# A change to a kernel

A Trainium2 kernel in raw Bass. Each change is traced through the code before it is run; then its result is given, and at the end why.

## The inputs

From the reference program:

~~~python
kernel_name = 'mk_dlrm_tower_d1_rec_r8_e1ff2c'
~~~

The reference program's inputs, by name, type and shape:

~~~text
r_bottom_mlp_out: float32 [512, 128]
ids: int32 [512, 27]
tbl_0: float32 [125000, 128]
tbl_1: float32 [12500, 128]
tbl_2: float32 [1000, 128]
tbl_3: float32 [1000, 128]
tbl_4: float32 [1250, 128]
tbl_5: float32 [1250, 128]
tbl_6: float32 [12500, 128]
tbl_7: float32 [12500, 128]
tbl_8: float32 [1250, 128]
tbl_9: float32 [12500, 128]
tbl_10: float32 [1000, 128]
tbl_11: float32 [1000, 128]
tbl_12: float32 [1000, 128]
tbl_13: float32 [12500, 128]
tbl_14: float32 [1000, 128]
tbl_15: float32 [1000, 128]
tbl_16: float32 [1250, 128]
tbl_17: float32 [1000, 128]
tbl_18: float32 [12500, 128]
tbl_19: float32 [1250, 128]
tbl_20: float32 [1000, 128]
tbl_21: float32 [1000, 128]
tbl_22: float32 [1250, 128]
tbl_23: float32 [12500, 128]
tbl_24: float32 [12500, 128]
tbl_25: float32 [1000, 128]
tbl_26: float32 [1000, 128]
W_top1: float32 [607, 512]
b_top1: float32 [512]
W_top2: float32 [512, 256]
b_top2: float32 [256]
W_top3: float32 [256, 1]
~~~

## The kernel

This version passes the check below.

~~~python
from contextlib import ExitStack
from itertools import combinations
import concourse.bass as bass
from concourse import mybir
F32 = mybir.dt.float32
F16 = mybir.dt.float16
I16 = mybir.dt.int16
F32R = mybir.dt.float32r
I32 = mybir.dt.int32
ALU = mybir.AluOpType
ACT = mybir.ActivationFunctionType
P = 128
QUAD = 32
PER_GRAM = P // QUAD
N_PAIRED = 10
N_SINGLE = 2
N_LONG = 1
WARM_UP = 72
TABLE_RING = 3
TABLE_K = 8
HALF = 4
QUARTER = 2
HOT_RING = 5
SPLIT_RING = 3
LONG_K = 10
ACT_SINGLE = ((7,), (7,), (3, 7))
ACT_PAIR = ((7,), (3, 7))
IN_FLIGHT = 2
ONE_HOT_ROWS = 2048
SIDE = 2
RUNS_A_GROUP = 2
FIRST_RUNS = 2
KEEP_WARM = 8
def pair_slots(feat):
    cols = feat - 1
    tiles = 3
    extra = cols - 2 * tiles * PER_GRAM
    short = [extra + 1 + tiles * (PER_GRAM - 1 - r) for r in range(PER_GRAM)]
    long = [cols + 1 - tiles * (PER_GRAM - r) for r in range(PER_GRAM)]
    free_row = [min(long[r] + tiles - 1, QUAD - 1 - (short[r] + tiles - 1)) for r in range(PER_GRAM)]
    free_row[-1] = QUAD - (short[-1] + tiles - 1)
    extra_row = free_row[-1] - extra
    assert extra >= 0 and cols < QUAD
    for r in range(PER_GRAM):
        assert free_row[r] >= long[r] + tiles - 1 and free_row[r] + short[r] + tiles - 1 <= QUAD - (r < PER_GRAM - 1)
    assert extra_row >= long[-1] + extra - 1
    return tiles, extra, short, long, free_row, extra_row
def plan_tables(vocab):
    least = min(vocab)
    assert least % TABLE_K == 0 and least * LONG_K // TABLE_K < ONE_HOT_ROWS
    small = [f for f in range(len(vocab)) if vocab[f] == least]
    longer = [f for f in range(len(vocab)) if vocab[f] * TABLE_K == least * LONG_K]
    def runs_without(one_hot):
        runs = []
        for f in range(len(vocab)):
            if f in one_hot:
                continue
            if runs and runs[-1][-1] == f - 1 and len(runs[-1]) < 4:
                runs[-1].append(f)
            else:
                runs.append([f])
        return runs
    choices = [(fs, long) for fs in combinations(small, N_SINGLE + N_PAIRED) for long in combinations(longer, N_LONG)]
    one_hot, long = min(choices, key=lambda c: len(runs_without(c[0] + c[1])))
    return one_hot[:N_SINGLE] + long + one_hot[N_SINGLE:], runs_without(one_hot + long)
def dlrm_tower_kernel(nc, bottom_t, ids, ids_t, tables, w1_ab, w1_tiles, w2, b2, w3, out):
    B, FEAT = ids.shape
    D = bottom_t.shape[0]
    N1, N2 = w2.shape
    CHUNKS = B // P
    COLS = FEAT - 1
    TILES, EXTRA, SHORT, LONG, FREE_ROW, EXTRA_ROW = pair_slots(FEAT)
    STAGE = EXTRA + TILES
    GROUPS = P // PER_GRAM
    BANKS = 4
    BANK = 512
    K1 = N1 // P
    loaded, without = plan_tables([t.shape[0] for t in tables])
    N_ALL = len(loaded)
    ALONE = N_SINGLE + N_LONG
    groups = [(n,) for n in range(ALONE)] + [(n, n + 1) for n in range(ALONE, N_ALL, 2)]
    FULL = len(groups)
    TP = tables[loaded[0]].shape[0] // TABLE_K
    TP16 = TP // 16 * 16
    blocks = [tables[loaded[of[0]]].shape[0] // TP for of in groups]
    quarters = [blocks[g] // QUARTER for g in range(FULL)]
    halves = [-(-blocks[g] // HALF) for g in range(FULL)]
    QUARTERS_BY = [sum(quarters[:g + 1]) for g in range(FULL)]
    HALVES_BY = [sum(halves[:g + 1]) for g in range(FULL)]
    half_quarters = [QUARTERS_BY[g] - quarters[g] + min((h + 1) * HALF // QUARTER, quarters[g])
                     for g in range(FULL) for h in range(halves[g])]
    act_blocks = [ACT_SINGLE[g] if g < ALONE else ACT_PAIR[(g - ALONE) % 2] for g in range(FULL)]
    ACT_HOT_BY = [sum(map(len, act_blocks[:g + 1])) for g in range(FULL)]
    DVE_HOT_BY = [sum(blocks[:g + 1]) - ACT_HOT_BY[g] for g in range(FULL)]
    PAIRS_BY = [sum(len(of) > 1 for of in groups[:g + 1]) for g in range(FULL)]
    LAST = CHUNKS - 1
    sizes = [[16, 16]] * CHUNKS
    gram_units = []
    for c in range(CHUNKS):
        for u, n in enumerate(sizes[c]):
            gram_units.append((c, sum(sizes[c][:u]), n, len(gram_units) % BANKS))
    UNITS_BY = [sum(len(sizes[b]) for b in range(c + 1)) for c in range(CHUNKS)]
    runs = [list(without) for c in range(CHUNKS)]
    end_run = runs[LAST].pop()
    runs[LAST] += [end_run[:-1], end_run[-1:]]
    RUNS = [len(runs[c]) for c in range(CHUNKS)]
    LATE_RUNS = [2 * (c == LAST) for c in range(CHUNKS)]
    early = [(c, i) for c in range(2) for i in range(RUNS[c])]
    early_in = [min(FIRST_RUNS + j // RUNS_A_GROUP, FULL - 1) for j in range(len(early))]
    assert RUNS[0] % 2 == 0 and sum(g == FULL - 1 for g in early_in) <= RUNS_A_GROUP
    slot = {f: i for i, f in enumerate(f for run in runs[0] for f in run)}
    pt_order = [(c, i) for c in range(CHUNKS) for i in range(RUNS[c])]
    with ExitStack() as ctx:
        def sb(name, shape, dt=F32):
            return ctx.enter_context(nc.sbuf_tensor(name, shape, dt))
        def ps(name, shape):
            return ctx.enter_context(nc.psum_tensor(name, shape, F32))
        def sem(name):
            return ctx.enter_context(nc.semaphore(name))
        ids_sb = sb("ids_sb", [P, CHUNKS * FEAT], I32)
        ids_b = sb("ids_b", [P, TABLE_RING, 2, B], I16)
        row_i = sb("row_i", [P, TABLE_K + LONG_K], I32)
        row_f = sb("row_f", [P, TABLE_K + LONG_K])
        tbl = sb("tbl", [P, TABLE_RING, 2 * TABLE_K, D])
        high = sb("high", [P, SPLIT_RING, 2, HALF, D], F32R)
        low = sb("low", [P, SPLIT_RING, 2, HALF, D], F32R)
        hot = sb("hot", [P, HOT_RING, QUARTER, 2, B], F32R)
        rows = sb("rows", [P, 2, len(slot), D])
        ET = sb("ET", [P, CHUNKS, P // SIDE, QUAD, SIDE])
        Z = sb("Z", [P, 2, 2 * STAGE, P])
        W1Z = sb("W1Z", [P, TILES, N1])
        W1A_B = sb("W1A_B", [P, 2, N1])
        W2S = sb("W2S", [P, K1, N2])
        W3S = sb("W3S", [P, N2])
        b2_sb = sb("b2_sb", [P, N2])
        ident = sb("ident", [P, P])
        ones = sb("ones", [1, P])
        warm = sb("warm", [P, P], F16)
        botT = sb("botT", [P, CHUNKS, P])
        H1T = sb("H1T", [P, K1, P])
        H2 = sb("H2", [P, N2])
        y = sb("y", [P, CHUNKS])
        pT = [ps(f"pT{i}", [P, BANK]) for i in range(2)]
        pG = ps("pG", [P, BANKS * BANK])
        pH = ps("pH", [P, K1 * P])
        pF = ps("pF", [P, N2])
        spare_use = (LAST, RUNS[LAST] - 2)
        pH_last = pT[pt_order.index(spare_use) % 2]
        pF_last = pT[1 - pt_order.index(spare_use) % 2][:, 0:N2]
        ids_in = sem("ids_in")
        tbl_in = [sem(f"tbl_in_{n}") for n in range(N_ALL)]
        ids_b_in = [sem(f"ids_b_in_{n}") for n in range(N_ALL)]
        tbl_half_in = sem("tbl_half_in")
        bot_in = sem("bot_in")
        w1ab_in = sem("w1ab_in")
        weights_in = sem("weights_in")
        w1z_in = sem("w1z_in")
        rows_in = [[sem(f"rows_in_{c}_{i}") for i in range(RUNS[c])] for c in range(CHUNKS)]
        ident_zero = sem("ident_zero")
        ident_done = sem("ident_done")
        row_i_done = sem("row_i_done")
        row_f_done = sem("row_f_done")
        high_done = sem("high_done")
        low_done = sem("low_done")
        hot_done = sem("hot_done")
        away_done = sem("away_done")
        hot_act_done = sem("hot_act_done")
        quarters_used = sem("quarters_used")
        first_looked_up = sem("first_looked_up")
        end_moved = sem("end_moved")
        lookup_moved = sem("lookup_moved")
        pads_done = sem("pads_done")
        w1ab_done = sem("w1ab_done")
        transposed = sem("transposed")
        et_act = sem("et_act")
        et_dve = sem("et_dve")
        grams = sem("grams")
        z_act = sem("z_act")
        z_dve = sem("z_dve")
        packed = [sem(f"packed_{c}") for c in range(CHUNKS)]
        packed_pool = sem("packed_pool")
        packed_act = sem("packed_act")
        warm_done = sem("warm_done")
        dense1 = sem("dense1")
        z_zeroed = sem("z_zeroed")
        ones_done = sem("ones_done")
        h1_done = sem("h1_done")
        dense2 = sem("dense2")
        h2_done = sem("h2_done")
        y_done = sem("y_done")
        out_done = sem("out_done")
        block = ctx.enter_context(nc.Block())
        def mover(i):
            return (et_dve, et_act)[i % 2]
        def moved_until(c, i):
            return sum(len(range(i % 2, RUNS[b], 2)) for b in range(c)) + i // 2 + 1
        def transposed_until(c, i):
            return sum(RUNS[:c]) + i + 1
        def units_of(c):
            return range(UNITS_BY[c] - len(sizes[c]), UNITS_BY[c])
        def unit_before(k):
            return k - BANKS if k >= BANKS else None
        def lookup_bank(g, m):
            at = (g % 2 * 2 + m) * BANK
            return pG[:, at:at + B]
        def table_blocks(g, ks):
            count = len(groups[g])
            if count == 1:
                return tbl[0:TP, g % TABLE_RING, ks, :]
            return tbl[0:TP, g % TABLE_RING, :, :].rearrange("p (m k) d -> p m k d", m=count)[:, :, ks, :]
        def half_blocks(part, g, h):
            count, slot_of = len(groups[g]), (HALVES_BY[g] - halves[g] + h) % SPLIT_RING
            n = min(HALF, blocks[g] - h * HALF)
            return part[0:TP, slot_of, 0, 0:n, :] if count == 1 else part[0:TP, slot_of, 0:count, 0:n, :]
        def hot_block(g, k):
            q = (QUARTERS_BY[g] - quarters[g] + k // QUARTER) % HOT_RING
            return hot[0:TP, q, k % QUARTER, 0:len(groups[g]), :]
        def row_number(g, k):
            return row_f[0:TP, TABLE_K * (blocks[g] > TABLE_K) + k:TABLE_K * (blocks[g] > TABLE_K) + k + 1]
        def wait_half_free(eng, g, h):
            before = HALVES_BY[g] - halves[g] + h - SPLIT_RING
            if before >= 0:
                eng.wait_ge(quarters_used, half_quarters[before])
        def wait_hot_free(eng, g, k):
            before = QUARTERS_BY[g] - quarters[g] + k // QUARTER - HOT_RING
            if before >= 0:
                eng.wait_ge(quarters_used, before + 1)
        def pack(eng, c, r):
            n = SHORT[r] + TILES - 1
            return eng.dma_start(Z[QUAD * r + FREE_ROW[r]:QUAD * r + FREE_ROW[r] + n, c % 2, STAGE + EXTRA:2 * STAGE, :],
                                 Z[QUAD * r:QUAD * r + n, c % 2, EXTRA:STAGE, :])
        def pack_extra(eng, c):
            at = P - QUAD
            return eng.dma_start(Z[at + EXTRA_ROW:at + EXTRA_ROW + EXTRA, c % 2, STAGE + EXTRA:STAGE + 2 * EXTRA, :],
                                 Z[at:at + EXTRA, c % 2, 0:EXTRA, :])
        @block.sync
        def _(sp):
            sp.dma_start(ids_sb[:, :], ids.rearrange("(p c) f -> p (c f)", c=CHUNKS)).then_inc(ids_in, 16)
            for g, members in enumerate(groups):
                if g >= TABLE_RING:
                    sp.wait_ge(hot_done, DVE_HOT_BY[g - TABLE_RING])
                    sp.wait_ge(away_done, ACT_HOT_BY[g - TABLE_RING])
                    sp.wait_ge(low_done, HALVES_BY[g - TABLE_RING])
                for m, n in enumerate(members):
                    f = loaded[n]
                    sp.dma_start(ids_b[:, g % TABLE_RING, m, :], ids_t[f:f + 1, :].to_broadcast([P, B])
                                 ).then_inc(ids_b_in[n], 16)
                for m, n in enumerate(members):
                    if g < TABLE_RING and n >= IN_FLIGHT:
                        sp.wait_ge(tbl_in[n - IN_FLIGHT], 32)
                    t = tables[loaded[n]].rearrange("(p k) d -> p k d", k=blocks[g])
                    for ks in ((slice(0, HALF), slice(HALF, TABLE_K)) if n == 0 else (slice(0, blocks[g]),)):
                        landed = tbl_half_in if ks.stop < TABLE_K else tbl_in[n]
                        to = slice(m * TABLE_K + ks.start, m * TABLE_K + ks.stop)
                        sp.dma_start(tbl[0:TP16, g % TABLE_RING, to, :], t[0:TP16, ks, :]).then_inc(landed, 16)
                        sp.dma_start(tbl[TP16:TP, g % TABLE_RING, to, :], t[TP16:TP, ks, :]).then_inc(landed, 16)
            sp.dma_start(W1A_B[:, :, :], w1_ab).then_inc(w1ab_in, 16)
            sp.dma_start(botT[:, :, :], bottom_t.rearrange("d (c p) -> d c p", c=CHUNKS)).then_inc(bot_in, 16)
            sp.dma_start(W1Z[:, :, :], w1_tiles).then_inc(w1z_in, 16)
            sp.dma_start(b2_sb[:, :], b2.rearrange("(a n) -> a n", a=1).to_broadcast([P, N2])).then_inc(weights_in, 16)
            sp.dma_start(W2S[:, :, :], w2.rearrange("(k p) n -> p k n", p=P)).then_inc(weights_in, 16)
            sp.dma_start(W3S[:, :], w3.rearrange("n a -> a n").to_broadcast([P, N2])).then_inc(weights_in, 16)
            for c in range(CHUNKS):
                sp.wait_ge(z_dve, UNITS_BY[c])
                sp.wait_ge(z_act, UNITS_BY[c])
                for r in range(PER_GRAM if 0 < c < LAST else PER_GRAM // 2):
                    pack(sp, c, r).then_inc(packed[c], 16)
                if 0 < c < LAST:
                    pack_extra(sp, c).then_inc(packed[c], 16)
                if c == 0:
                    pack(sp, c, PER_GRAM // 2).then_inc(packed[c], 16)
            sp.wait_ge(y_done, CHUNKS)
            sp.dma_start(out.rearrange("(p c) a -> p (c a)", c=CHUNKS), y[:, :]).then_inc(out_done, 16)
            sp.wait_ge(out_done, 16)
        @block.gpsimd
        def _(pool):
            pool.wait_ge(ident_zero, 1)
            pool.affine_select(out=ident[:, :], in_=ident[:, :], compare_op=ALU.not_equal, fill=1.0,
                               base=0, pattern=[[-1, P]], channel_multiplier=1).then_inc(ident_done, 1)
            pool.iota(row_i[:, 0:TABLE_K], pattern=[[1, TABLE_K]], base=0, channel_multiplier=TABLE_K).then_inc(row_i_done, 1)
            pool.iota(row_i[:, TABLE_K:], pattern=[[1, LONG_K]], base=0, channel_multiplier=LONG_K).then_inc(row_i_done, 1)
            pool.wait_ge(ids_in, 16)
            for c in range(CHUNKS):
                for i, run in enumerate(runs[c]):
                    if c >= 2:
                        pool.wait_ge(transposed, transposed_until(c - 2, max(
                            j for j, before in enumerate(runs[c - 2]) if set(before) & set(run))))
                    for f in run:
                        pool.indirect_dma_start(
                            out=rows[:, c % 2, slot[f], :], out_offset=None, in_=tables[f][:, :],
                            in_offset=bass.IndirectOffsetOnAxis(ap=ids_sb[:, c * FEAT + f:c * FEAT + f + 1], axis=0),
                        ).then_inc(rows_in[c][i], 16)
            pool.wait_ge(z_dve, UNITS_BY[LAST])
            pool.wait_ge(z_act, UNITS_BY[LAST])
            pack(pool, LAST, PER_GRAM - 1).then_inc(packed_pool, 16)
        def move_run(engine_copy, eng, c, i):
            eng.wait_ge(transposed, transposed_until(c, i))
            f0, n = runs[c][i][0], len(runs[c][i])
            engine_copy(ET[:, c, :, f0:f0 + n, :].rearrange("d q f a -> d f q a"),
                        pT[pt_order.index((c, i)) % 2][:, 0:n * P].rearrange("d (f q a) -> d f q a", q=P // SIDE, a=SIDE)
                        ).then_inc(mover(i), 1)
        def move_gram(engine_copy, eng, k, half, moved):
            c, g0, count, bank = gram_units[k]
            eng.wait_ge(grams, k + 1)
            if c >= 2 and g0 == 0:
                eng.wait_ge(dense1, c - 1)
            at = g0 * PER_GRAM
            for s in (2 * half, 2 * half + 1):
                for r in range(PER_GRAM):
                    n = TILES + EXTRA * (r == PER_GRAM - 1)
                    by = LONG[r] - SHORT[r]
                    at_col = bank * BANK + SHORT[r] + TILES - n - 1
                    corner = pG[QUAD * s:QUAD * s + COLS, at_col:at_col + 1]
                    to = Z[QUAD * r:QUAD * r + COLS, c % 2, :, at:at + count * PER_GRAM
                           ].rearrange("m (g t) (j s a) -> m g t j s a", g=2, s=PER_GRAM, a=SIDE)
                    of = bass.AP(tensor=corner.tensor, offset=corner.offset,
                                 ap=[corner.ap[0], [by, 2], [1, n], [SIDE * QUAD, count // SIDE], [QUAD, SIDE]])
                    last = engine_copy(to[:, :, STAGE - n:STAGE, :, s, :], of)
            last.then_inc(moved, 1)
        @block.scalar
        def _(act):
            def make_high(g, h):
                wait_half_free(act, g, h)
                for n in groups[g]:
                    act.wait_ge(tbl_half_in if n == 0 and h == 0 else tbl_in[n], 32)
                ks = slice(h * HALF, min((h + 1) * HALF, blocks[g]))
                nc.scalar.copy(half_blocks(high, g, h), table_blocks(g, ks)).then_inc(high_done, 1)
            def one_hot_blocks(g, ks):
                for n in groups[g]:
                    act.wait_ge(ids_b_in[n], 16)
                if g == 0:
                    act.wait_ge(row_f_done, 1)
                for k in ks:
                    made = ACT_HOT_BY[g] - len(act_blocks[g]) + act_blocks[g].index(k)
                    wait_hot_free(act, g, k)
                    nc.scalar.activation(hot_block(g, k), ids_b[0:TP, g % TABLE_RING, 0:len(groups[g]), :], ACT.Abs, scale=-1.0,
                                         bias=row_number(g, k)).then_inc(away_done, 1)
                    act.wait_ge(away_done, made + 1)
                    nc.scalar.activation(hot_block(g, k), hot_block(g, k), ACT.Relu, scale=-1.0, bias=1.0).then_inc(hot_act_done, 1)
            def move_lookup(g):
                for m, n in enumerate(groups[g]):
                    if n == N_ALL - 1:
                        continue
                    if m + 1 < len(groups[g]):
                        act.wait_ge(first_looked_up, PAIRS_BY[g])
                    else:
                        act.wait_ge(quarters_used, QUARTERS_BY[g])
                    nc.scalar.copy(ET[:, :, :, loaded[n], :].rearrange("d c q a -> d (c q) a"),
                                   lookup_bank(g, m).rearrange("d (q a) -> d q a", a=SIDE)).then_inc(lookup_moved, 1)
            def zero_pads():
                nc.scalar.memzero(ET[:, :, :, FEAT:QUAD, :].rearrange("d c q f a -> d (c q) (f a)")).then_inc(pads_done, 1)
            zero_pads()
            make_high(0, 0)
            make_high(0, 1)
            one_hot_blocks(0, act_blocks[0])
            for g in range(FULL):
                if g + 1 < FULL:
                    make_high(g + 1, 0)
                if g:
                    move_lookup(g - 1)
                if g + 1 < FULL:
                    one_hot_blocks(g + 1, [k for k in act_blocks[g + 1] if k < HALF])
                    for h in range(1, halves[g + 1]):
                        make_high(g + 1, h)
                    one_hot_blocks(g + 1, [k for k in act_blocks[g + 1] if k >= HALF])
                for j, (c, i) in enumerate(early):
                    if i % 2 == 1 and early_in[j] == g:
                        move_run(nc.scalar.copy, act, c, i)
            move_lookup(FULL - 1)
            def relu_h1(c):
                act.wait_ge(dense1, c + 1)
                half = K1 // 2
                for k in (0, half):
                    src = pH[:, k * P:(k + half) * P]
                    if c == LAST and k == half:
                        act.wait_ge(dense1, c + 2)
                        src = pH_last[:, 0:half * P]
                    nc.scalar.activation(H1T[:, k:k + half, :].rearrange("n k p -> n (k p)"),
                                         src, ACT.Relu).then_inc(h1_done, 1)
            def runs_of(c, first, end):
                for i in range(first, end):
                    if i % 2 == 1:
                        move_run(nc.scalar.copy, act, c, i)
            act.wait_ge(z_zeroed, 1)
            act.wait_ge(ones_done, 1)
            first, second = units_of(0)
            move_gram(nc.scalar.copy, act, first, 1, z_act)
            move_gram(nc.scalar.copy, act, second, 1, z_act)
            act.wait_ge(z_dve, UNITS_BY[0])
            act.wait_ge(z_act, UNITS_BY[0])
            pack(nc.scalar, 0, PER_GRAM - 1).then_inc(packed[0], 16)
            pack_extra(nc.scalar, 0).then_inc(packed[0], 16)
            first, second = units_of(1)
            move_gram(nc.scalar.copy, act, first, 1, z_act)
            move_gram(nc.scalar.copy, act, second, 1, z_act)
            move_run(nc.scalar.copy, act, 2, 1)
            relu_h1(0)
            runs_of(2, 2, RUNS[2])
            first, second = units_of(2)
            move_gram(nc.scalar.copy, act, first, 1, z_act)
            relu_h1(1)
            move_gram(nc.scalar.copy, act, second, 1, z_act)
            runs_of(3, 0, RUNS[3])
            for k in units_of(LAST):
                move_gram(nc.scalar.copy, act, k, 1, z_act)
            act.wait_ge(z_dve, UNITS_BY[LAST])
            act.wait_ge(z_act, UNITS_BY[LAST])
            pack(nc.scalar, LAST, PER_GRAM // 2).then_inc(packed_act, 16)
            pack_extra(nc.scalar, LAST).then_inc(packed_act, 16)
            relu_h1(LAST)
        @block.vector
        def _(dve):
            nc.vector.memset(ident[:, :], 0.0).then_inc(ident_zero, 1)
            nc.vector.memset(warm[:, :], 0.0).then_inc(warm_done, 1)
            nc.vector.memset(Z[:, :, :, :], 0.0).then_inc(z_zeroed, 1)
            dve.wait_ge(row_i_done, 2)
            nc.vector.tensor_copy(row_f[:, :], row_i[:, :]).then_inc(row_f_done, 1)
            dve.wait_ge(z_zeroed, 1)
            nc.vector.memset(Z[0:QUAD, :, 2 * STAGE - 1, :], 1.0).then_inc(ones_done, 1)
            nc.vector.memset(ones[:, :], 1.0).then_inc(ones_done, 1)
            dve.wait_ge(row_f_done, 1)
            def prepare(g):
                for n in groups[g]:
                    dve.wait_ge(ids_b_in[n], 16)
                for k in range(blocks[g]):
                    if k not in act_blocks[g]:
                        wait_hot_free(dve, g, k)
                        nc.vector.tensor_scalar(hot_block(g, k), ids_b[0:TP, g % TABLE_RING, 0:len(groups[g]), :],
                                                row_number(g, k), None, ALU.is_equal).then_inc(hot_done, 1)
                    if k % HALF == 1:
                        h = k // HALF
                        ks = slice(h * HALF, min((h + 1) * HALF, blocks[g]))
                        wait_half_free(dve, g, h)
                        dve.wait_ge(high_done, HALVES_BY[g] - halves[g] + h + 1)
                        nc.vector.tensor_tensor(half_blocks(low, g, h), table_blocks(g, ks), half_blocks(high, g, h),
                                                ALU.subtract).then_inc(low_done, 1)
            for g in range(FULL):
                prepare(g)
                for j, (c, i) in enumerate(early):
                    if i % 2 == 0 and early_in[j] == g - 1:
                        move_run(nc.vector.tensor_copy, dve, c, i)
            dve.wait_ge(w1ab_in, 16)
            nc.vector.tensor_tensor(W1A_B[:, 0, :], W1A_B[:, 0, :], W1A_B[:, 1, :], ALU.add).then_inc(w1ab_done, 1)
            for j, (c, i) in enumerate(early):
                if i % 2 == 0 and early_in[j] == FULL - 1:
                    move_run(nc.vector.tensor_copy, dve, c, i)
            dve.wait_ge(quarters_used, QUARTERS_BY[FULL - 1])
            for cs in (slice(0, 1), slice(1, CHUNKS)):
                nc.vector.tensor_copy(ET[:, cs, :, loaded[-1], :].rearrange("d c q a -> d (c q) a"),
                                      lookup_bank(FULL - 1, 1)[:, cs.start * P:cs.stop * P].rearrange("d (q a) -> d q a", a=SIDE)
                                      ).then_inc(end_moved, 1)
            def dense3(c):
                dve.wait_ge(dense2, c + 1)
                if c == 0:
                    dve.wait_ge(weights_in, 3 * 16)
                if c:
                    dve.wait_ge(y_done, c)
                h2 = pF_last
                if c < LAST:
                    nc.vector.tensor_tensor(H2[:, :], pF[:, :], b2_sb[:, :], ALU.add).then_inc(h2_done, 1)
                    dve.wait_ge(h2_done, c + 1)
                    h2 = H2
                nc.vector.scalar_tensor_tensor(out=H2[:, :], in0=h2[:, :], scalar=0.0, in1=W3S[:, :],
                                               op0=ALU.max, op1=ALU.mult, accum_out=y[:, c:c + 1]).then_inc(y_done, 1)
            def runs_of(c, first, end):
                for i in range(first, end):
                    if i % 2 == 0:
                        move_run(nc.vector.tensor_copy, dve, c, i)
            first, second = units_of(0)
            move_gram(nc.vector.tensor_copy, dve, first, 0, z_dve)
            move_gram(nc.vector.tensor_copy, dve, second, 0, z_dve)
            first, second = units_of(1)
            move_gram(nc.vector.tensor_copy, dve, first, 0, z_dve)
            move_run(nc.vector.tensor_copy, dve, 2, 0)
            move_gram(nc.vector.tensor_copy, dve, second, 0, z_dve)
            runs_of(2, 1, RUNS[2])
            dense3(0)
            first, second = units_of(2)
            move_gram(nc.vector.tensor_copy, dve, first, 0, z_dve)
            move_run(nc.vector.tensor_copy, dve, 3, 0)
            move_gram(nc.vector.tensor_copy, dve, second, 0, z_dve)
            runs_of(3, 1, RUNS[3] - LATE_RUNS[3])
            dense3(1)
            runs_of(3, RUNS[3] - LATE_RUNS[3], RUNS[3])
            for k in units_of(LAST):
                move_gram(nc.vector.tensor_copy, dve, k, 0, z_dve)
            dve.wait_ge(dense1, LAST)
            for k in (0, K1 // 2):
                nc.vector.tensor_scalar(H1T[:, k:k + K1 // 2, :].rearrange("n k p -> n (k p)"), pH[:, k * P:(k + K1 // 2) * P],
                                        0.0, None, ALU.max).then_inc(h1_done, 1)
            dense3(LAST - 1)
            dense3(LAST)
        @block.tensor
        def _(pe):
            def free_pt(use):
                k = pt_order.index(use)
                if k >= 2:
                    before = pt_order[k - 2]
                    pe.wait_ge(mover(before[1]), moved_until(*before))
                return pT[k % 2]
            def transpose_run(c, i):
                pe.wait_ge(rows_in[c][i], 16 * len(runs[c][i]))
                bank = free_pt((c, i))
                for x, f in enumerate(runs[c][i]):
                    last = nc.tensor.transpose(bank[:, x * P:(x + 1) * P], rows[:, c % 2, slot[f], :], ident[:, :])
                last.then_inc(transposed, 1)
            def dense_layer2(c):
                if c == 0:
                    pe.wait_ge(weights_in, 3 * 16)
                if 0 < c < LAST:
                    pe.wait_ge(h2_done, c)
                for k in range(K1):
                    if k % (K1 // 2) == 0:
                        pe.wait_ge(h1_done, 2 * c + k // (K1 // 2) + 1)
                    last = nc.tensor.matmul((pF if c < LAST else pF_last)[:, :], H1T[:, k, :], W2S[:, k, :],
                                            start=k == 0 and c < LAST, stop=k == K1 - 1)
                last.then_inc(dense2, 1)
            pe.wait_ge(warm_done, 1)
            for x in range(WARM_UP):
                nc.tensor.matmul(pF[:, 0:P], warm[:, :], warm[:, :], start=True, stop=True)
            def look_up(g):
                if g >= 2:
                    pe.wait_ge(lookup_moved, groups[g - 2][-1] + 1)
                members = range(len(groups[g]))
                def products(part, m, ks):
                    for k in ks:
                        h = k // HALF
                        if part is high:
                            if k % HALF == 0 and m == 0:
                                pe.wait_ge(high_done, HALVES_BY[g] - halves[g] + h + 1)
                            if m == 0 and k in act_blocks[g]:
                                pe.wait_ge(hot_act_done, ACT_HOT_BY[g] - len(act_blocks[g]) + act_blocks[g].index(k) + 1)
                            elif m == 0:
                                pe.wait_ge(hot_done, DVE_HOT_BY[g] - sum(j >= k and j not in act_blocks[g] for j in range(blocks[g])) + 1)
                        elif k % HALF == 0 and m == 0:
                            pe.wait_ge(low_done, HALVES_BY[g] - halves[g] + h + 1)
                        weights = half_blocks(part, g, h)
                        done = nc.tensor.matmul(lookup_bank(g, m), weights[:, m, k % HALF, :] if len(members) > 1 else weights[:, k % HALF, :],
                                                hot_block(g, k)[:, m, :], start=part is high and k == 0,
                                                stop=part is low and k == blocks[g] - 1)
                    return done
                for first in range(0, blocks[g] - QUARTER, QUARTER):
                    ks = range(first, first + QUARTER)
                    for m in members:
                        products(high, m, ks)
                    for m in members:
                        done = products(low, m, ks)
                    done.then_inc(quarters_used, 1)
                    if g == FULL - 1 and first == QUARTER:
                        transpose_early(g)
                ks = range(blocks[g] - QUARTER, blocks[g])
                for m in members:
                    products(high, m, ks)
                    done = products(low, m, ks)
                    done.then_inc(quarters_used if m == members[-1] else first_looked_up, 1)
            def transpose_early(g):
                for j, (c, i) in enumerate(early):
                    if early_in[j] == g:
                        transpose_run(c, i)
            pe.wait_ge(ident_done, 1)
            for g in range(FULL):
                look_up(g)
                if g < FULL - 1:
                    transpose_early(g)
            def dense_layer1(c, weights, acts, units=range(K1), first=False, last=False):
                for k in units:
                    bank, at, clears = pH, k, k == 0
                    if c == LAST and k >= K1 // 2:
                        bank, at, clears = pH_last, k - K1 // 2, k == K1 // 2
                    done = nc.tensor.matmul(bank[:, at * P:(at + 1) * P], weights[:, k * P:(k + 1) * P], acts,
                                            start=first and clears, stop=last, skip_group_check=True)
                return done
            def dense_layer1_bottom(c, units=range(K1)):
                if c:
                    pe.wait_ge(h1_done, 2 * c)
                else:
                    pe.wait_ge(bot_in, 16)
                    pe.wait_ge(w1ab_done, 1)
                if c == LAST and K1 - 1 in units:
                    pe.wait_ge(mover(spare_use[1]), moved_until(*spare_use))
                dense_layer1(c, W1A_B[:, 0, :], botT[:, c, :], units, first=True)
            def wait_banks(k):
                if unit_before(k) is not None:
                    pe.wait_ge(z_dve, unit_before(k) + 1)
                    pe.wait_ge(z_act, unit_before(k) + 1)
            def keep_warm(k):
                wait_banks(k)
                at = gram_units[k][3] * BANK
                for x in range(KEEP_WARM):
                    nc.tensor.matmul(pG[:, at:at + P], warm[:, :], warm[:, :], start=True, stop=True)
            def gram_unit(k):
                c, g0, count, bank = gram_units[k]
                wait_banks(k)
                for j in range(count):
                    q0 = (g0 + j) // SIDE * PER_GRAM
                    four = ET[:, c, q0:q0 + PER_GRAM, :, (g0 + j) % SIDE]
                    at = bank * BANK + j * QUAD
                    for s in range(PER_GRAM):
                        last = nc.tensor.matmul(pG[QUAD * s:QUAD * s + COLS, at:at + COLS], four[:, s, 0:COLS], four[:, s, 1:FEAT],
                                                start=True, stop=True, tile_position=(0, QUAD * s))
                last.then_inc(grams, 1)
            def pair_tile(c, t, units=range(K1)):
                return dense_layer1(c, W1Z[:, t, :], Z[:, c % 2, STAGE + EXTRA + t, :], units, last=t == TILES - 1)
            def wait_packed(c):
                if c < LAST:
                    pe.wait_ge(packed[c], 16 * (PER_GRAM + 1))
                else:
                    pe.wait_ge(packed[c], 16 * (PER_GRAM // 2))
                    pe.wait_ge(packed_act, 2 * 16)
                    pe.wait_ge(packed_pool, 16)
            def wait_runs(c):
                for i in range(RUNS[c] - 2, RUNS[c]):
                    pe.wait_ge(mover(i), moved_until(c, i))
            def pairs(c, tiles=range(TILES)):
                for t in tiles:
                    done = pair_tile(c, t)
                if TILES - 1 in tiles:
                    done.then_inc(dense1, 1)
            def stay_busy():
                for x in range(KEEP_WARM):
                    nc.tensor.matmul(pF[:, 0:P], warm[:, :], warm[:, :], start=True, stop=True)
            pe.wait_ge(pads_done, 1)
            pe.wait_ge(lookup_moved, N_ALL - 1)
            pe.wait_ge(end_moved, 1)
            wait_runs(0)
            first, second = units_of(0)
            gram_unit(first)
            dense_layer1_bottom(0)
            gram_unit(second)
            pe.wait_ge(end_moved, 2)
            wait_runs(1)
            first, second = units_of(1)
            gram_unit(first)
            transpose_run(2, 0)
            gram_unit(second)
            transpose_run(2, 1)
            stay_busy()
            pe.wait_ge(ones_done, 1)
            pe.wait_ge(w1z_in, 16)
            wait_packed(0)
            pairs(0)
            transpose_run(2, 2)
            transpose_run(2, 3)
            dense_layer2(0)
            dense_layer1_bottom(1)
            for i in range(4, RUNS[2]):
                transpose_run(2, i)
            first, second = units_of(2)
            keep_warm(first)
            wait_runs(2)
            gram_unit(first)
            wait_packed(1)
            pairs(1)
            transpose_run(3, 0)
            gram_unit(second)
            transpose_run(3, 1)
            dense_layer2(1)
            dense_layer1_bottom(2)
            for i in range(2, RUNS[3]):
                transpose_run(3, i)
            first, second = units_of(3)
            keep_warm(first)
            wait_runs(3)
            gram_unit(first)
            wait_packed(2)
            pairs(2, [0])
            gram_unit(second)
            pairs(2, range(1, TILES))
            pe.wait_ge(ones_done, 2)
            nc.tensor.matmul(pF_last[:, :], ones[0:1, :], b2_sb[0:1, :], start=True, stop=False)
            dense_layer1_bottom(3)
            dense_layer2(2)
            wait_packed(3)
            for units in (range(K1 // 2), range(K1 // 2, K1)):
                for t in range(TILES):
                    done = pair_tile(3, t, units)
                done.then_inc(dense1, 1)
            dense_layer2(3)
def kernel(**inputs):
    import numpy as np
    import concourse.bacc as bacc
    from concourse.bass_utils import run_bass_kernel_spmd
    n_tables = sum(name.startswith("tbl_") for name in inputs)
    tables = [np.ascontiguousarray(inputs[f"tbl_{i}"]) for i in range(n_tables)]
    bottom = np.asarray(inputs["r_bottom_mlp_out"])
    ids = np.ascontiguousarray(inputs["ids"])
    w1 = np.asarray(inputs["W_top1"])
    w2 = np.ascontiguousarray(inputs["W_top2"])
    n_ids, feat = ids.shape
    d, n1 = bottom.shape[1], w1.shape[1]
    chunks = n_ids // P
    pair_rows = feat * (feat - 1) // 2
    tiles, extra, short, long, free_row, extra_row = pair_slots(feat)
    w1_tiles = np.zeros((P, tiles, n1), w1.dtype)
    def put(f, row, t):
        at = d + f * (f - 1) // 2
        w1_tiles[row:row + f, t] = w1[at:at + f]
    for r in range(PER_GRAM):
        for t in range(tiles):
            put(long[r] + t, QUAD * r, t)
            put(short[r] + t, QUAD * r + free_row[r], t)
    for t in range(extra):
        put(t + 1, P - QUAD + extra_row, t)
    w1_tiles[QUAD - 1, tiles - 1] = np.asarray(inputs["b_top1"])
    w1_ab = np.ascontiguousarray(np.stack([w1[0:d], w1[d + pair_rows:d + pair_rows + d]], axis=1))
    def by_chunk(a):
        return np.ascontiguousarray(a.reshape(P, chunks, -1).transpose(2, 1, 0).reshape(-1, n_ids))
    nc = bacc.Bacc("TRN2", target_bir_lowering=False, num_devices=1)
    arrays = {}
    def given(name, a):
        arrays[f"in_{name}"] = a
        return nc.dram_tensor(f"in_{name}", a.shape, mybir.dt.from_np(a.dtype), kind="ExternalInput").ap()
    out = nc.dram_tensor("out_y", (n_ids, 1), F32, kind="ExternalOutput").ap()
    dlrm_tower_kernel(nc, given("bottom_t", by_chunk(bottom)), given("ids", ids), given("ids_t", by_chunk(ids).view(np.int16)[:, ::2].copy()),
                      [given(f"tbl_{i}", t) for i, t in enumerate(tables)],
                      given("w1_ab", w1_ab), given("w1_tiles", w1_tiles), given("W_top2", w2),
                      given("b_top2", np.ascontiguousarray(inputs["b_top2"])),
                      given("W_top3", np.ascontiguousarray(inputs["W_top3"])), out)
    r = run_bass_kernel_spmd(nc, [arrays], core_ids=[0])
    return r.results[0]["out_y"]
~~~

## The check

Each version is built for the chip and then run in the instruction-level simulator with its race detector on. The run must end, and the outputs must be finite and agree with the reference within bounds. A version can fail by a data race, a semaphore race, a deadlock, NaN or inf, wrong values, a read of memory that it has not written, or a refusal by the build. The simulator fills memory that was never written with NaN and refuses most reads of bytes that still belong to an earlier tile.

## Change 1, to the kernel above

~~~diff
--- before.py
+++ after.py
@@ -28,6 +28,7 @@
 IN_FLIGHT = 2
 ONE_HOT_ROWS = 2048
 SIDE = 2
+TOGETHER = 2
 RUNS_A_GROUP = 2
 FIRST_RUNS = 2
 KEEP_WARM = 8
@@ -98,7 +99,7 @@
     gram_units = []
     for c in range(CHUNKS):
         for u, n in enumerate(sizes[c]):
-            gram_units.append((c, sum(sizes[c][:u]), n, len(gram_units) % BANKS))
+            gram_units.append((c, sum(sizes[c][:u]), n, u * 2))
     UNITS_BY = [sum(len(sizes[b]) for b in range(c + 1)) for c in range(CHUNKS)]
     runs = [list(without) for c in range(CHUNKS)]
     end_run = runs[LAST].pop()
@@ -199,7 +200,7 @@
         def units_of(c):
             return range(UNITS_BY[c] - len(sizes[c]), UNITS_BY[c])
         def unit_before(k):
-            return k - BANKS if k >= BANKS else None
+            return k - 2 if k >= 2 else None
         def lookup_bank(g, m):
             at = (g % 2 * 2 + m) * BANK
             return pG[:, at:at + B]
@@ -309,12 +310,12 @@
                 for r in range(PER_GRAM):
                     n = TILES + EXTRA * (r == PER_GRAM - 1)
                     by = LONG[r] - SHORT[r]
-                    at_col = bank * BANK + SHORT[r] + TILES - n - 1
+                    at_col = bank * BANK + COLS * (s % TOGETHER) + SHORT[r] + TILES - n - 1
                     corner = pG[QUAD * s:QUAD * s + COLS, at_col:at_col + 1]
                     to = Z[QUAD * r:QUAD * r + COLS, c % 2, :, at:at + count * PER_GRAM
                            ].rearrange("m (g t) (j s a) -> m g t j s a", g=2, s=PER_GRAM, a=SIDE)
                     of = bass.AP(tensor=corner.tensor, offset=corner.offset,
-                                 ap=[corner.ap[0], [by, 2], [1, n], [SIDE * QUAD, count // SIDE], [QUAD, SIDE]])
+                                 ap=[corner.ap[0], [by, 2], [1, n], [SIDE * QUAD * TOGETHER, count // SIDE], [QUAD * TOGETHER, SIDE]])
                     last = engine_copy(to[:, :, STAGE - n:STAGE, :, s, :], of)
             last.then_inc(moved, 1)
         @block.scalar
@@ -594,9 +595,12 @@
                 for j in range(count):
                     q0 = (g0 + j) // SIDE * PER_GRAM
                     four = ET[:, c, q0:q0 + PER_GRAM, :, (g0 + j) % SIDE]
-                    at = bank * BANK + j * QUAD
-                    for s in range(PER_GRAM):
-                        last = nc.tensor.matmul(pG[QUAD * s:QUAD * s + COLS, at:at + COLS], four[:, s, 0:COLS], four[:, s, 1:FEAT],
+                    at = bank * BANK + j * QUAD * TOGETHER
+                    rows_out = QUAD * (TOGETHER - 1) + COLS
+                    for s in range(0, PER_GRAM, TOGETHER):
+                        some = four[:, s:s + TOGETHER]
+                        last = nc.tensor.matmul(pG[QUAD * s:QUAD * s + rows_out, at:at + TOGETHER * COLS],
+                                                some.rearrange("d s f -> d (s f)")[:, 0:rows_out], some[:, :, 1:FEAT],
                                                 start=True, stop=True, tile_position=(0, QUAD * s))
                 last.then_inc(grams, 1)
             def pair_tile(c, t, units=range(K1)):
@@ -626,8 +630,8 @@
             first, second = units_of(0)
             gram_unit(first)
             dense_layer1_bottom(0)
+            pe.wait_ge(end_moved, 2)
             gram_unit(second)
-            pe.wait_ge(end_moved, 2)
             wait_runs(1)
             first, second = units_of(1)
             gram_unit(first)
~~~

### Trace

1. Hunks, in order.
 - `TOGETHER = 2`: new constant.
 - `gram_units` bank: `len(gram_units) % BANKS` becomes `u * 2`, so pG banks 0 or 2.
 - `unit_before`: distance 4 becomes 2, which changes the wait values on z_dve and z_act.
 - `move_gram`: the column offset gains `COLS * (s % TOGETHER)`. The unit strides double, so reads reach over two banks of pG.
 - `gram_unit`: two matmuls per j instead of four, with wider stationary, moving and output operands. ET and pG are touched.
 - `pe.wait_ge(end_moved, 2)` moves ahead of `gram_unit(second)` of chunk 0.

2. Sizes. `pair_slots` needs 24 <= COLS < 32, and FEAT = 27 serves as the sample: COLS 26, EXTRA 2, SHORT = [12,9,6,3], LONG = [15,18,21,24]. CHUNKS is 4, since `B // P` is 512 // 128, and `sizes` gives two units of 16 per chunk. There are therefore eight units, 0 to 7. Even ones get bank 0, odd ones bank 2.

3. Footprint of one unit: `at = bank * BANK + j * QUAD * TOGETHER`, so j = 0 starts at column 0, j = 7 at 448, j = 8 at 512 and j = 15 at 960. Each output is 2*26 = 52 columns wide. Does any matmul straddle a 512-column bank? 448+52 = 500, and 512 is itself a start, so no. Even with COLS = 31, 62 fits in 64. Unit 0 covers banks 0 and 1, unit 1 banks 2 and 3 (up to 1024+960+52 = 2036 of 2048). This stays inside pG.

4. Matmul operands. `four = ET[:, c, q0:q0 + PER_GRAM, :, a]` has strides 64 for s and 2 for f (32 of them). `"d s f -> d (s f)"` merges because 64 = 32*2. Columns 0:58 are sample s features 0..31, then sample s+1 features 0..25. The moving operand `some[:, :, 1:FEAT]` is [128,2,26], or 52 columns, matching the output width. The output is 58 partitions from 0 or 64. A 58-column tile rounds to 64, and `tile_position=(0, QUAD * s)` is 0 or 64, equal to the output's start partition, as the Trainium skill's TensorE page requires. The output is flat while the moving operand has two free dims. The element counts agree, and the printed lines do not show a stricter shape check.

5. Which blocks hold the wanted grams? Sample s sits at rows 0..25, columns 0..25 of the pair. Sample s+1 sits at rows 32..57, columns 26..51. The off-diagonal blocks are cross products nobody reads. The mover takes `pG[QUAD * s:QUAD * s + COLS, ...]` with `COLS * (s % TOGETHER)`, so s = 1 reads partition 32 and column +26, and s = 3 reads partition 96 and column +26. Both agree.

6. Mover columns for r = 0: n = 3, by = 3, offset 12+3-3-1 = 11, reach 11..16. For r = 3: n = 5, by = 21, offset 0, last 0+21+4 = 25. All lie inside a 26-wide block, so the neighbouring block is not touched.

7. Mover unit strides. The destination splits (j s a) with SIDE = 2, so unit index j = 2*j' + a. The PSUM column is 64*(2j'+a) = 128*j' + 64*a. The new steps are `SIDE * QUAD * TOGETHER` = 128 and `QUAD * TOGETHER` = 64. They are right at j' = 0, 3 and 7 (960 for a = 1). The number of dims is the same as before, and the two inner ones still merge (128 = 2*64).

8. One read now covers two banks of the same partition. Is that legal for VectorE and ScalarE? The Trainium skill's page of advanced details states that TRN2 allows reading multiple PSUM banks with a single instruction. Partition step and dtype do not change. The builder's own opinion is not printed.

9. New bytes read: the stationary now includes features 27..31 of sample s. Who writes them? `zero_pads` clears `ET[:, :, :, FEAT:QUAD, :]` over all chunks, and PE does `pe.wait_ge(pads_done, 1)` before the first gram. Rows 26..31 of the output are finite and unread. The features themselves remain covered by lookup_moved, end_moved and wait_runs.

10. Accumulate bits. Every gram matmul has start=True and stop=True. A clear over the bank and two quadrants wipes only bits, not data, and nothing accumulates in pG during this stage. Earlier j's values survive.

11. First use of the banks after the lookups. groups holds 3 singles and 5 pairs, FULL = 8. The last group g = 7 uses banks 2 and 3. Bank 3, member 1, is read by VectorE in two copies that increment end_moved. All other lookup banks are read by ScalarE, covered by `lookup_moved >= 12`. Unit 0 writes banks 0 and 1 after end_moved >= 1, while the second copy may still be reading bank 3: distinct banks. Unit 1 writes banks 2 and 3. Would it collide with that second copy? The moved `end_moved >= 2` now stands directly before `gram_unit(second)`. That closes it, and VectorE increments end_moved before it waits on any gram, so no cycle arises.

12. Reuse. Unit k waits z_dve and z_act >= k-1, that is, units 0..k-2 were moved by both engines. Unit 2 overwrites banks 0 and 1 once unit 0 is out. Unit 3 overwrites 2 and 3 once both counts reach 2. Unit 7 needs 6. Each counter rises once per unit on one in-order engine, at the last copy. `last.then_inc(moved, 1)` follows earlier copies; the Trainium skill calls ScalarE and VectorE queues strict FIFO, and the structure of this increment is unchanged.

13. `keep_warm(4)` writes bank 0 after z >= 3, so unit 2 is out; `keep_warm(6)` after z >= 5. Both write 128 columns in bank 0, which the following gram unit overwrites on the same engine where it is read. Sound.

14. Do tighter waits make a cycle?
 - Unit 2 needs unit 0 moved: needs grams >= 1, z_zeroed and ones_done, all earlier.
 - Unit 3 needs unit 1 moved: DVE and ACT reach it without depending on later PE work (ACT's pack waits on z counts only after it).
 - Unit 4 needs unit 2 moved: before move_run(2,0) on DVE, and before anything blocking on ACT.
 - Unit 5 needs unit 3: on DVE behind move_run(2,0), whose transpose PE issued before unit 3.
 - Unit 6 needs unit 4: the movers wait dense1 >= 1, from pairs(0), issued earlier.
 - Unit 7 needs unit 5: on DVE behind move_run(3,0), transposed before unit 5; on ACT behind relu_h1(1), which needs dense1 >= 2 from pairs(1), issued before unit 5. PE has moreover passed `wait_packed(2)`, which already implies six units moved.
 No cycle.

15. Concurrent access. DVE reads quadrants 0 and 1, ACT quadrants 2 and 3, still by `half`. The PSUM page allows different quadrants of one bank together. PE works in the opposite pair of banks. All matmuls use row tile 0, so no two row tiles meet in a bank.

16. Weighing. No wrong index, missing wait or cycle was found. The riskiest new access is unit 1's write into bank 3 against the final lookup copy, closed by the moved `pe.wait_ge(end_moved, 2)`; next is the two-bank mover read. What remains is a builder check on operand shapes. A pass is forecast.

Verdict before the run: it passes the check (chance of passing: 86 in 100).

### Result

The version passed the check. It also gave the right result on a Trainium2 chip.

## Why change 1 passed

A near version failed with a data race:

~~~text
PsumBankConflict: PSUM bank conflict (core 0): PE WRITE(pG) and the earlier DVE READ(pG) both use PSUM bank 5, partitions 0-31, and nothing orders them: the earlier instruction is DVE instruction #87 and engine PE is only synchronized with DVE instructions through #86.
Prior Instruction I-796 : DVE TensorCopy out=[dt.float32@ET_set+4148:[[16384, 128], [64, 192], [1, 2]]] in=[dt.float32@pG_set+1664:[[2048, 128], [1, 384]]]  update:S[end_moved]++1
[cut]
~~~

From that version to this one:

~~~diff
--- before.py
+++ after.py
@@ -631,6 +631,6 @@
             gram_unit(first)
             dense_layer1_bottom(0)
+            pe.wait_ge(end_moved, 2)
             gram_unit(second)
-            pe.wait_ge(end_moved, 2)
             wait_runs(1)
             first, second = units_of(1)
~~~

The delicate place is the first write of unit 1. With bank `u * 2` and `at = bank * BANK + j * QUAD * TOGETHER`, its j = 8..15 fall at pG columns 1536 to 2035, pG's bank 3. That bank is `lookup_bank(FULL - 1, 1)`, which VectorE empties in two copies, each incrementing `end_moved`; the second covers chunks 1 to 3.

The near version kept `pe.wait_ge(end_moved, 2)` after `gram_unit(second)`, so PE had waited only for the first copy. Its message fits: the DVE read at `pG_set+1664` with 384 columns is 1536+128 onward, the second copy, and PE is synchronized only through #86 while that copy is #87. The PE write is not named; it is likely the unit's first matmul with j >= 8.

With the wait moved ahead, both copies have finished. In the kernel before the change unit 1 sat in bank 1, and the wait stood before units 2 and 3, which used banks 2 and 3.

The rule is in the PSUM page: two engines may not touch one bank and quadrant together, so they must be ordered by bank, not by address. The message applies the same rule. Bank reuse afterwards is held by `return k - 2 if k >= 2 else None`. The near version on a chip: not run.

The trace in hindsight. Step 11 decided it: it put unit 1 in banks 2 and 3, found the second lookup copy in bank 3, and named the moved wait, which is what the near message shows.

Step 14 is false in "before anything blocking on ACT": ahead of unit 2, ScalarE executes `act.wait_ge(z_dve, UNITS_BY[0])` and the matching z_act wait, both for 2. Units 0 and 1 meet them, so there is still no cycle.

The doubts left in steps 4 and 8, on operand shapes and the two-bank read, were guesses about the builder; the build accepted both, and the chip run gave the right result.

To carry over. When a change gives a PSUM write a wider footprint or a new bank, recompute which banks each use covers and check that the wait for every earlier reader of those banks, including the last of several partial copies, comes before the first new write.
